# A change to a kernel

A Trainium2 kernel in raw Bass. Each change is traced through the code before it is run; then its result is given, and at the end why.

## The inputs

From the reference program:

~~~python
kernel_name = 'mk_decoder_postln_d1_seqx_r2_1c31dc'
~~~

The reference program's inputs, by name, type and shape:

~~~text
x: float32 [8, 512, 512]
ctx_1024: float32 [8, 512, 512]
L0_attn_qn_w: float32 [512]
L0_attn_qn_b: float32 [512]
L0_attn_q_w: float32 [512, 512]
L0_attn_q_b: float32 [512]
L0_attn_kvn_w: float32 [512]
L0_attn_kvn_b: float32 [512]
L0_attn_kv_w: float32 [512, 1024]
L0_attn_kv_b: float32 [1024]
L0_attn_out_w: float32 [512, 512]
L0_attn_out_b: float32 [512]
L0_attn_ln_w: float32 [32]
L0_attn_ln_b: float32 [32]
L0_attn_rh_w: float32 [512, 1]
L0_attn_rh_b: float32 [1]
L0_xattn_Wq: float32 [512, 512]
L0_xattn_Wk: float32 [512, 512]
L0_xattn_Wv: float32 [512, 512]
L0_ffn_cn_w1: float32 [512, 512]
L0_ffn_cn_b1: float32 [512]
L0_ffn_cn_w2: float32 [512, 256]
L0_ffn_cn_b2: float32 [256]
L0_ffn_cn_w3: float32 [256, 128]
L0_ffn_cn_b3: float32 [128]
L0_ffn_cn_w4: float32 [128, 1]
L0_ffn_cn_b4: float32 [1]
L0_ffn_gc_w1: float32 [512, 256]
L0_ffn_gc_b1: float32 [256]
L0_ffn_gc_w2: float32 [256, 128]
L0_ffn_gc_b2: float32 [128]
L0_ffn_gc_w3: float32 [128, 1]
L0_ffn_gc_b3: float32 [1]
L0_ffn_adaptive_range: float32 [1]
~~~

## The kernel

This version passes the check below. Parts that the changes do not touch are left out, as marked.

~~~python
from contextlib import ExitStack
import numpy as np
import concourse.bass as bass
from concourse import mybir
F32 = mybir.dt.float32
F32R = mybir.dt.float32r
ACT = mybir.ActivationFunctionType
ALU = mybir.AluOpType
AX_X = mybir.AxisListType.X
P = 128
B, S, D = 8, 512, 512
T = S // P
K = D // P
H, HD = 16, 32
# ... lines 15 to 17 left out
EPS = 1e-5
# ... lines 19 to 21 left out
PROJECT_DONE = (4, 8, 9, 10, 12, 14, 15, 16, 16, 16, 16, 16, 16, 16, 16, 16)
# ... lines 23 to 33 left out
ROW = 3 * HD
# ... lines 35 to 45 left out
    def next(self):
        self.n += 1
        return self.base + self.n
# ... lines 49 to 59 left out
        def sem(name):
            return ctx.enter_context(nc.semaphore("r_" + name))
# ... lines 62 to 65 left out
            self.xn = sb("xn", [P, 2, T, D])
# ... lines 67 to 78 left out
        self.x_in, self.c_in = [sem("x_in0"), sem("x_in1")], sem("c_in")
# ... lines 80 to 86 left out
        at = slice(half * K // 2, (half + 1) * K // 2)
# ... lines 88 to 90 left out
def attention_phase(nc, x, x1, w, ctx_in, w_next, ret):
    ctx = ExitStack()
    with ctx:
        def sb(name, shape, dt=F32):
            return ctx.enter_context(nc.sbuf_tensor("a_" + name, shape, dt))
        def sem(name):
            return ctx.enter_context(nc.semaphore("a_" + name))
# ... lines 98 to 121 left out
        minus_half = sb("minus_half", [P, T * HG])
# ... lines 123 to 138 left out
        with nc.sbuf_tensor("a_raw_q", [P, K, G, GQ], F32) as raw_q:
# ... lines 140 to 156 left out
        x_in, xvar_done, xrstd_done = sem("x_in"), sem("xvar_done"), sem("xrstd_done")
# ... lines 158 to 160 left out
        turned, mean_done, centred, squared = sem("turned"), sem("mean_done"), sem("centred"), sem("squared")
# ... lines 162 to 170 left out
        dve_step, pool_step = sem("dve_step"), sem("pool_step")
# ... lines 172 to 185 left out
        def run(unit):
# ... lines 187 to 190 left out
        def _(sp):
            def regroup(U, par):
# ... lines 193 to 195 left out
                for h in range(HG):
                    src = slice(h * HD, (h + 1) * HD)
# ... lines 198 to 200 left out
            def regroup_side(U, par, s):
                c = SIDES[s]
                sp.wait_ge(nTlo_done, 2 * U + s + 1)
                for h in range(HG):
                    src = slice(h * HD, (h + 1) * HD)
# ... lines 206 to 247 left out
        def _(pool):
# ... lines 249 to 259 left out
            def rotate(U, s):
# ... lines 261 to 279 left out
                nc.gpsimd.tensor_tensor(nv[:, :, :, HD // 2:HD], a0, a1, ALU.add).then_inc(turned, 1)
            def wide(a):
                return a.unsqueeze(2).broadcast_to((P, T * HG, HD))
            def centre(U, s):
                c = SIDES[s]
                pool.wait_ge(mean_done, 2 * U + s + 1)
                nc.gpsimd.tensor_tensor(n[:, c], n[:, c], wide(mean[:, c]), ALU.subtract).then_inc(centred, 1)
            def head_norm(U, s):
                c = SIDES[s]
                pool.wait_ge(var_done, 2 * U + s + 1)
                nc.gpsimd.tensor_tensor(rstd[:, c], rstd[:, c], minus_half[:, :], ALU.pow).then_inc(pool_step, 1)
# ... lines 291 to 300 left out
            def add_bias(b, t):
                pool.wait_ge(y_in, 16 * (b + 1))
                nc.gpsimd.tensor_tensor(y[:, t, :], y[:, t, :], out_bias[:, :], ALU.add).then_inc(y_biased, 1)
# ... lines 304 to 340 left out
            nc.gpsimd.tensor_tensor(ret.rstd[:, :], ret.rstd[:, :], minus_half[:, 0:T], ALU.pow).then_inc(ret.xrstd_done, 1)
        @block.vector
        def _(dve):
# ... lines 344 to 351 left out
            def x_stats(b, t):
                if t == 0:
                    dve.wait_ge(x_in, 16 * (b + 1))
# ... lines 355 to 358 left out
            def x_moments(b):
# ... lines 360 to 365 left out
                nc.vector.tensor_scalar(rstd_x[:, :], moments[:, :, 1], 1.0, EPS, ALU.mult, ALU.add).then_inc(xvar_done, 1)
            def x_radius():
                nc.vector.tensor_scalar(per_step[:, :], per_step[:, :], rh_b[:, 0:1], 0.01, ALU.add, ALU.mult).then_inc(dve_step, 1)
# ... lines 369 to 375 left out
                nc.vector.tensor_scalar(eps_next[:, :], per_step[:, :], EPS, None, ALU.mult).then_inc(dve_step, 1)
# ... lines 377 to 384 left out
            def z_low(b, t):
                at = slice(t * P, (t + 1) * P)
                dve.wait_ge(zhi_done, T * b + t + 1)
                nc.vector.tensor_tensor(zT_lo[:, :, at], bank_exp[t % 2][:, :].rearrange("p (k n) -> p k n", k=K),
                                        zT_hi[:, :, at].bitcast(F32), ALU.subtract).then_inc(zlo_done, 1)
            def save_qkv(U, g, t, bank):
                dve.wait_ge(qkv_done, T * U + t + 1)
                if t == 0:
                    if counts(U):
                        dve.wait_ge(turned, 2 * U)
                nc.vector.tensor_tensor(qk[:, t].rearrange("p h i -> p (h i)"), bank[:, 0:2 * GQ],
                                        qkv_bias[:, g, 0:2 * GQ], ALU.add)
                nc.vector.tensor_tensor(v[:, g, t, :], bank[:, 2 * GQ:3 * GQ],
                                        qkv_bias[:, g, 2 * GQ:3 * GQ], ALU.add).then_inc(qkv_saved, 1)
            def head_mean(U, s):
                c = SIDES[s]
                dve.wait_ge(turned, 2 * U + s + 1)
                nc.vector.tensor_reduce(mean[:, c], n[:, c], AX_X, ALU.add).then_inc(dve_step, 1)
                dve.wait_ge(dve_step, steps.next())
                nc.vector.tensor_scalar(mean[:, c], mean[:, c], 1.0 / HD, None, ALU.mult).then_inc(mean_done, 1)
            def head_var(U, s, first_of_batch):
# ... lines 406 to 410 left out
                nc.vector.tensor_reduce(rstd[:, c], turn[:, c, :].rearrange("p (n i) -> p n i", i=HD), AX_X, ALU.add).then_inc(dve_step, 1)
                dve.wait_ge(dve_step, steps.next())
                var = rstd[:, c].rearrange("p (t h) -> p t h", t=T)
                nc.vector.scalar_tensor_tensor(var, var, 1.0 / HD, eps_now[:, :].unsqueeze(2).broadcast_to((P, T, HG)),
                                               ALU.mult, ALU.add).then_inc(var_done, 1)
            def turn_low(U, s, bank):
                c = SIDES[s]
                dve.wait_ge(nThi_done, 2 * U + s + 1)
                nc.vector.tensor_tensor(nT_lo[:, c, :], bank[:, :], nT_hi[:, c, :].bitcast(F32),
                                        ALU.subtract).then_inc(nTlo_done, 1)
# ... lines 421 to 446 left out
            def attn_low(W, g):
                dve.wait_ge(attn_high, W + 1)
                nc.vector.tensor_tensor(attnT_lo[:, g, :], bank_o[:, :], attnT_hi[:, g, :].bitcast(F32),
                                        ALU.subtract).then_inc(attnT_done, 1)
            def add_out(b, t, bank):
                dve.wait_ge(y_biased, T * b + t + 1)
                dve.wait_ge(out_done, T * b + t + 1)
                nc.vector.tensor_tensor(y[:, t, :], bank[:, :], y[:, t, :],
                                        ALU.add).then_inc(y_sum, 1)
            def next_lower(m, half):
                raw, hi, lo = ret.split_part(m, half)
                dve.wait_ge(ret.w_high, SPLITS.index((m, half)) + 1)
                nc.vector.tensor_tensor(lo, raw, hi.bitcast(F32), ALU.subtract).then_inc(ret.w_low, 1)
            def next_stats():
                dve.wait_ge(ret.x_in[0], 16)
# ... lines 462 to 469 left out
                nc.vector.tensor_scalar(ret.rstd[:, :], ret.moments[:, :, 1], 1.0, EPS, ALU.mult, ALU.add).then_inc(ret.xvar_done, 1)
            def next_norm():
                dve.wait_ge(ret.xrstd_done, 1)
                for t in range(T):
                    nc.vector.tensor_scalar(ret.xn[:, 0, t, :], ret.xn[:, 0, t, :], ret.moments[:, t, 0:1], ret.rstd[:, t:t + 1],
                                            ALU.subtract, ALU.mult).then_inc(ret.x_done, 1)
# ... lines 476 to 532 left out
            def rotate(U, s):
# ... lines 534 to 545 left out
                nc.vector.tensor_tensor(nv[:, :, :, 0:HD // 2], a0, a1, ALU.subtract).then_inc(dve_step, 1)
# ... lines 547 to 550 left out
                nc.vector.tensor_tensor(nv[:, :, :, HD // 2:HD], a0, a1, ALU.add).then_inc(turned, 1)
            dve.wait_ge(x_in, 16)
# ... lines 553 to 595 left out
            nc.vector.tensor_tensor(wo_lo[:, :, :], raw_out, wo_hi[:, :, :].bitcast(F32), ALU.subtract).then_inc(out_low, 1)
# ... lines 597 to 623 left out
        def _(act):
            def x_norm(b, t):
# ... lines 626 to 628 left out
                nc.scalar.activation(z[:, t, :], z[:, t, :], ACT.Identity, bias=shift_x[:, t:t + 1],
                                     scale=rstd_x[:, t:t + 1]).then_inc(z_done, 1)
            def z_high(b, t):
# ... lines 632 to 635 left out
                nc.scalar.activation(zT_hi[:, :, at], bank_exp[t % 2][:, :].rearrange("p (k n) -> p k n", k=K),
                                     ACT.Copy).then_inc(zhi_done, 1)
# ... lines 638 to 641 left out
            def turn_high(U, s, bank):
# ... lines 643 to 647 left out
                nc.scalar.activation(nT_hi[:, c, :], bank[:, :], ACT.Copy).then_inc(nThi_done, 1)
            def sum_exps(U, par, i):
# ... lines 650 to 653 left out
                nc.scalar.activation(bank_max[i % NB][:, :], bank_max[i % NB][:, :], ACT.Exp,
                                     bias=neg_max[:, t, ROW + h:ROW + h + 1],
                                     accum_out=sums[:, par, t, h:h + 1]).then_inc(summed, 1)
            def save_inverse(U):
# ... lines 658 to 660 left out
                nc.scalar.activation(inverse[:, :], bank_t[0][:, :], ACT.Copy).then_inc(inverse_saved, 1)
            def save_max(U, par):
                act.wait_ge(maxrow_done, U + 1)
                for h in range(2):
                    nc.scalar.activation(stack[ROW:ROW + HG, par, h, :], bank_max[1][ROW:ROW + HG, :],
                                         ACT.Copy).then_inc(maxrow_saved, 1)
# ... lines 667 to 672 left out
            def attn_hi(W, g):
# ... lines 674 to 676 left out
                nc.scalar.activation(attnT_hi[:, g, :], bank_o[:, :], ACT.Copy).then_inc(attn_high, 1)
            def next_higher(m, half):
                raw, hi, lo = ret.split_part(m, half)
                act.wait_ge(ret.load_w, 16 * 3)
                nc.scalar.activation(hi, raw, ACT.Copy).then_inc(ret.w_high, 1)
# ... lines 682 to 707 left out
            def w_higher(k, c, g0, g1):
                raw = raw_q[:, k, g0:g1] if c == 0 else raw_kv[:, k, c - 1, g0:g1]
                return nc.scalar.activation(w_hi[:, k, g0:g1, c * GQ:(c + 1) * GQ], raw, ACT.Copy,
                                            scale=norm_wb[:, min(c, 1), k:k + 1])
# ... lines 712 to 725 left out
            nc.scalar.activation(wo_hi[:, :, :], raw_out, ACT.Copy).then_inc(out_high, 1)
# ... lines 727 to 741 left out
        def _(pe):
# ... lines 743 to 815 left out
            def project_item(b, g, m):
                U = G * b + g
                t, k = divmod(m, K)
                one = 1 if g == 0 else 2
                if k == 0:
# ... lines 821 to 829 left out
                    else:
                        pe.wait_ge(qkv_saved, T * (U + 3) + t + 1 - one)
# ... lines 832 to 859 left out
            def unit(b, g, left, more):
                U = G * b + g
                for i in range(T * HG):
# ... lines 863 to 865 left out
                    items = list(within(PROJECT_DONE, i)) if left >= 3 else []
# ... lines 867 to 909 left out
            def bias_products(g0, g1):
                for c in range(3):
                    for k in range(K):
                        src = raw_q[:, k, g0:g1] if c == 0 else raw_kv[:, k, c - 1, g0:g1]
# ... lines 914 to 950 left out
            pe.wait_ge(attnT_done, G * B)
# ... lines 952 to 974 left out
class Coupling:
    def __init__(self, nc, ctx):
        def sem(name):
            return ctx.enter_context(nc.semaphore("f_" + name))
# ... lines 979 to 997 left out
        self.x_in, self.split_low, self.last_out = sem("x_in"), sem("split_low"), sem("last_out")
# ... lines 999 to 1007 left out
def retention_phase(nc, x1, ctx_in, x2, w, ret, w_next, cou):
    with ExitStack() as ctx:
        def sb(name, shape, dt=F32):
            return ctx.enter_context(nc.sbuf_tensor("r_" + name, shape, dt))
        def sem(name):
            return ctx.enter_context(nc.semaphore("r_" + name))
        sb("room", [P, (ROOM_W + ROOM_Z + ROOM_STACK) // 4])
        part, xn, cn, stats, moments, rstd = ret.part, ret.xn, ret.cn, ret.stats, ret.moments, ret.rstd
# ... lines 1016 to 1018 left out
        minus_half = sb("minus_half", [P, T])
# ... lines 1020 to 1025 left out
        ystats, ymoments = sb("ystats", [P, T, 6]), sb("ymoments", [P, 2, T, 2])
        yrstd, yshift = sb("yrstd", [P, 2, T]), sb("yshift", [P, 2, T])
# ... lines 1028 to 1034 left out
        x_in, c_in = ret.x_in, ret.c_in
# ... lines 1036 to 1041 left out
        y_done, y_sum, x2_out = sem("y_done"), sem("y_sum"), [sem("x2_out0"), sem("x2_out1")]
        ystats_done, ymoments_done, yvar_done = sem("ystats_done"), sem("ymoments_done"), sem("yvar_done")
        yrstd_done, yshift_done, y_normed = sem("yrstd_done"), sem("yshift_done"), sem("y_normed")
        dve_step, pool_step = sem("dve_step"), sem("pool_step")
# ... lines 1046 to 1048 left out
        def a_batch(do, b, par, nxt=True):
            ages = {"now": (b, par), "next": (b + 1, 1 - par) if nxt else None}
# ... lines 1051 to 1053 left out
        def run(do, tables=lambda: None):
# ... lines 1055 to 1064 left out
        def _(sp):
            def load_in(b, par, pairs):
                if counts(32 * pairs):
                    sp.wait_ge(x2_out[par], 32 * pairs)
                sp.dma_start(xn[:, par], rows(x1, b)).then_inc(x_in[par], 16)
# ... lines 1070 to 1072 left out
            def store(b, par):
                out = rows(x2, b)
                for half in range(2):
                    at = slice(2 * half, 2 * half + 2)
                    sp.wait_ge(y_normed, T * b + 2 * half + 2)
                    sp.dma_start(out[:, at], xn[:, par, at]).then_inc(cou.last_out if b == B - 1 else x2_out[par], 16)
            for dst, src in loads:
                sp.dma_start(dst, src).then_inc(load, 16)
# ... lines 1081 to 1083 left out
            sp.wait_ge(v_done, T * B)
            sp.dma_start(cou.raw1, w_next["cn_w1"].rearrange("(k p) n -> p k n", p=P)).then_inc(cou.load_first, 16)
            sp.dma_start(cou.xn[:, :, :], rows(x2, 0)).then_inc(cou.x_in, 16)
# ... lines 1087 to 1089 left out
            for dst, src in loads_w:
                sp.dma_start(dst, src).then_inc(cou.load, 16)
# ... lines 1092 to 1096 left out
            for dst, src in loads_small:
                sp.dma_start(dst, src).then_inc(cou.load_small, 16)
            store(B - 1, 1)
            sp.wait_ge(cou.load_small, 16 * len(loads_small))
            for par in range(2):
                sp.wait_ge(x2_out[par], 32 * (B // 2 - par))
        @block.gpsimd
        def _(pool):
# ... lines 1105 to 1109 left out
            nc.gpsimd.memset(minus_half[:, :], -0.5).then_inc(pool_step, 1)
            pool.wait_ge(pool_step, steps.next())
            def x_rstd(b, par, _):
                pool.wait_ge(xvar_done, b + 1)
                nc.gpsimd.tensor_tensor(rstd[:, :], rstd[:, :], minus_half[:, :], ALU.pow).then_inc(xrstd_done, 1)
            def rotate(b, par, j):
# ... lines 1116 to 1118 left out
                nc.gpsimd.tensor_tensor(a[:, 2], a[:, 2], a[:, 3], ALU.add).then_inc(turned_kq, 1)
            def out_rstd(b, par, half):
                at = slice(2 * half, 2 * half + 2)
                pool.wait_ge(yvar_done, 2 * b + half + 1)
                nc.gpsimd.tensor_tensor(yrstd[:, par, at], yrstd[:, par, at], minus_half[:, 0:2], ALU.pow).then_inc(yrstd_done, 1)
                pool.wait_ge(yrstd_done, 2 * b + half + 1)
                nc.gpsimd.tensor_tensor(yshift[:, par, at], yshift[:, par, at], yrstd[:, par, at], ALU.mult).then_inc(yshift_done, 1)
# ... lines 1126 to 1130 left out
        def _(dve):
            steps = Steps()
            def x_stats(b, par, _):
                dve.wait_ge(x_in[par], 8 * (b - par) + 16)
# ... lines 1135 to 1142 left out
                nc.vector.tensor_scalar(rstd[:, :], moments[:, :, 1], 1.0, EPS, ALU.mult, ALU.add).then_inc(xvar_done, 1)
            def normalise_x(b, par, half):
                dve.wait_ge(xrstd_done, b + 1)
                for t in (2 * half, 2 * half + 1):
                    nc.vector.tensor_scalar(xn[:, par, t, :], xn[:, par, t, :], moments[:, t, 0:1], rstd[:, t:t + 1],
                                            ALU.subtract, ALU.mult).then_inc(x_done, 1)
            def turned(b, par, arg):
# ... lines 1150 to 1152 left out
                nc.vector.tensor_tensor(inT_lo[:, m, :, at], bank_in[m][t][:, :].rearrange("p (k n) -> p k n", k=K),
                                        inT_hi[:, m, :, at].bitcast(F32), ALU.subtract).then_inc(t_lo, 1)
# ... lines 1155 to 1173 left out
            def v_low(b, par, t):
                dve.wait_ge(v_hi_done, T * b + t + 1)
                nc.vector.tensor_tensor(v_lo[:, t, :], bank_t[t % 2][:, :], v_hi[:, t, :].bitcast(F32),
                                        ALU.subtract).then_inc(v_lo_done, 1)
# ... lines 1178 to 1186 left out
            def scores_low(b, par, mt):
                n = S - mt * P
                dve.wait_ge(s_hi_done, T * b + mt + 1)
                nc.vector.tensor_tensor(s_lo[:, mt, S - n:S], part[:, mt % 2, 0, 0:n],
                                        s_hi[:, mt, S - n:S].bitcast(F32), ALU.subtract).then_inc(s_lo_done, 1)
            def add_out(b, par, t):
                dve.wait_ge(y_done, T * b + t + 1)
                nc.vector.tensor_tensor(xn[:, par, t, :], bank_s[t % 2][:, :], xn[:, par, t, :], ALU.add).then_inc(y_sum, 1)
                dve.wait_ge(y_sum, T * b + t + 1)
                nc.vector.bn_stats(ystats[:, t, :], xn[:, par, t, :]).then_inc(ystats_done, 1)
            def out_moments(b, par, half):
# ... lines 1198 to 1204 left out
                nc.vector.tensor_scalar(yrstd[:, par, at], ymoments[:, par, at, 1], 1.0, EPS, ALU.mult, ALU.add).then_inc(yvar_done, 1)
            def next_lower(b, par, i):
                raw, sign, hi, lo = cou.splits()[i]
                dve.wait_ge(cou.split_high, i + 1)
                nc.vector.scalar_tensor_tensor(lo, raw, sign, hi.bitcast(F32), ALU.mult, ALU.subtract).then_inc(cou.split_low, 1)
            do = {"x_stats": x_stats, "x_norm": normalise_x, "turned": turned, "rotate": multiply, "kq_out": kq_low,
                  "v_out": v_low, "mask": mask_scores, "s_out": scores_low, "add": add_out,
                  "moments": out_moments, "c_split": next_lower}
            run(do, lambda: dve.wait_ge(load, 16 * len(loads)))
        @block.scalar
        def _(act):
            def turned(b, par, arg):
# ... lines 1217 to 1224 left out
                nc.scalar.activation(inT_hi[:, m, :, at], bank_in[m][t][:, :].rearrange("p (k n) -> p k n", k=K),
                                     ACT.Copy).then_inc(t_hi, 1)
# ... lines 1227 to 1234 left out
            def v_high(b, par, t):
                act.wait_ge(v_done, T * b + t + 1)
                if counts(b):
                    act.wait_ge(y_done, T * b)
                nc.scalar.activation(v_hi[:, t, :], bank_t[t % 2][:, :], ACT.Copy).then_inc(v_hi_done, 1)
            def scores_high(b, par, mt):
                n = S - mt * P
                act.wait_ge(s_masked, T * b + mt + 1)
                nc.scalar.activation(s_hi[:, mt, S - n:S], part[:, mt % 2, 0, 0:n], ACT.Copy).then_inc(s_hi_done, 1)
            def normalise_out(b, par, half):
                act.wait_ge(yshift_done, 2 * b + half + 1)
                for t in (2 * half, 2 * half + 1):
                    nc.scalar.activation(xn[:, par, t, :], xn[:, par, t, :], ACT.Identity, bias=yshift[:, par, t:t + 1],
                                         scale=yrstd[:, par, t:t + 1]).then_inc(y_normed, 1)
            def next_higher(b, par, i):
                raw, sign, hi, lo = cou.splits()[i]
                act.wait_ge(cou.load_first, 16)
                nc.scalar.activation(hi, raw, ACT.Copy, scale=sign).then_inc(cou.split_high, 1)
# ... lines 1253 to 1255 left out
        def _(pe):
# ... lines 1257 to 1261 left out
            def turn(b, par, arg):
# ... lines 1263 to 1275 left out
                src = xn[:, par, t] if m == 0 else cn[:, t]
# ... lines 1277 to 1279 left out
            def project_pair(b, par, j):
                m, half = divmod(j, 2)
                src = 1 - m
# ... lines 1283 to 1315 left out
            def weigh(b, par, t):
                at = slice(t * P, (t + 1) * P)
# ... lines 1318 to 1327 left out
                last.then_inc(y_done, 1)
            pe.wait_ge(const_done, 1)
            pe.wait_ge(ret.w_low, len(SPLITS))
            run({"pair": project_pair, "v": project_v, "turn": turn, "scores": scores, "weigh": weigh})
CYCLES = 3
STAGES = [
    ("first", "new", 0), ("l3", "run", 0), ("scale", "old", 0), ("first_out", "new", 0), ("l3_out", "run", 0),
    ("factors", "old", 0), ("first_low", "new", 0), ("first", "new", (1, 0)), ("z", "run", 0), ("first", "new", (1, 1)),
    ("couple", "run", 0), ("first", "new", 2), ("first_out", "new", 1), ("first", "new", 3),
    ("mul", "run", (1, 0)), ("mul", "run", (1, 1)), ("mix", "run", (1, 0)), ("mix", "run", (1, 1)),
    ("mul", "run", (1, 2)), ("mix", "run", (1, 2)), ("mixed", "run", (1, 0)), ("l2", "run", (1, 0)),
    ("mul", "run", (1, 3)), ("mix", "run", (1, 3)), ("mixed", "run", (1, 1)), ("l2", "run", (1, 1)),
    ("mixed", "run", (1, 2)), ("l2", "run", (1, 2)), ("mixed", "run", (1, 3)), ("l2", "run", (1, 3)),
    ("y_scale", "old", 0), ("y_scale", "old", 1), ("first_low", "new", 1), ("y", "old", 0), ("y", "old", 1), ("first_out", "new", 2), ("second", "new", 0),
    ("l2_out", "run", 1), ("y_scale", "old", 2), ("y_scale", "old", 3), ("first_out", "new", 3), ("second_out", "new", 0), ("first_low", "new", 2),
    ("l3", "run", 1), ("twist", "run", 0), ("l3_out", "run", 1), ("second", "new", 1),
    ("twist", "run", 1), ("first_low", "new", 3), ("second_out", "new", 1), ("z", "run", 1), ("gate", "new", 0),
    ("couple", "run", 1),
    ("second", "new", 2), ("gate", "new", 1), ("second", "new", 3),
    ("mul", "run", (2, 0)), ("mul", "run", (2, 1)), ("mix", "run", (2, 0)), ("mix", "run", (2, 1)),
    ("mul", "run", (2, 2)), ("mix", "run", (2, 2)), ("mixed", "run", (2, 0)), ("l2", "run", (2, 0)),
    ("mul", "run", (2, 3)), ("mix", "run", (2, 3)), ("mixed", "run", (2, 1)),
    ("l2", "run", (2, 1)), ("second_out", "new", 2), ("mixed", "run", (2, 2)), ("l2", "run", (2, 2)),
    ("mixed", "run", (2, 3)), ("l2", "run", (2, 3)), ("sums", "run", 0), ("second_out", "new", 3),
    ("y", "old", 2),
# ... lines 1353 to 1361 stand in the diff
            return ctx.enter_context(nc.sbuf_tensor("f_" + name, shape, dt))
        def sem(name):
            return ctx.enter_context(nc.semaphore("f_" + name))
        xT_hi, xT_lo = sb("xT_hi", [P, 2, K, S], F32R), sb("xT_lo", [P, 2, K, S], F32R)
        tw = sb("tw", [P, 2, K, S])
        sb("room", [P, (ROOM_Z + ROOM_STACK) // 4])
        xf, xn, xw, gw1, gw2, gw3 = cou.xf, cou.xn, cou.xw, cou.gw1, cou.gw2, cou.gw3
        w1_hi, w1_lo, w2_hi, w2_lo = cou.w1_hi, cou.w1_lo, cou.w2_hi, cou.w2_lo
        w3_hi, w3_lo, w4_hi, w4_lo = cou.w3_hi, cou.w3_lo, cou.w4_hi, cou.w4_lo
        biases, derived = cou.biases, cou.derived
        ident = sb("ident", [P, P])
        minus_half = sb("minus_half", [P, T])
# ... lines 1374 to 1384 left out
        scale, turned_rows, crossed = sb("scale", [P, 3, T]), sb("turned_rows", [P, 3, T]), sb("crossed", [P, 2, T])
        y = sb("y", [P, T, D])
        ystats, ymoments = sb("ystats", [P, T, 6]), sb("ymoments", [P, T, 2])
        yrstd, yshift = sb("yrstd", [P, T]), sb("yshift", [P, T])
# ... lines 1389 to 1392 left out
        const_done, x_in, xf_in = sem("const_done"), cou.x_in, sem("xf_in")
        twisted = sem("twisted")
        t_done, t_hi, t_lo = sem("t_done"), sem("t_hi"), sem("t_lo")
        first_done, first_hi, first_lo, first_saved = sem("first_done"), sem("first_hi"), sem("first_lo"), sem("first_saved")
        second_done, second_saved = sem("second_done"), sem("second_saved")
        mixed_done, mix_hi, mix_lo = sem("mixed_done"), sem("mix_hi"), sem("mix_lo")
        l2_done, l2_hi, l2_lo = sem("l2_done"), sem("l2_hi"), sem("l2_lo")
        l3_done, l3_hi, l3_lo = sem("l3_done"), sem("l3_hi"), sem("l3_lo")
        z_done, tanh_done, coupled = sem("z_done"), sem("tanh_done"), sem("coupled")
        mean_done, g_done, g_act, base_done = sem("mean_done"), sem("g_done"), sem("g_act"), sem("base_done")
        scale_t, scale_done, y_scaled, yvar_done = sem("scale_t"), sem("scale_done"), sem("y_scaled"), sem("yvar_done")
        yrstd_done, yshift_done, y_done, y_out = sem("yrstd_done"), sem("yshift_done"), sem("y_done"), sem("y_out")
# ... lines 1405 to 1412 stand in the diff
            for name, _, arg in STAGES:
                if name in ("transpose", "turned") and name in do:
                    do[name](0, 0, arg)
            if "split" in do:
                for i in range(K, 9):
# ... lines 1418 to 1424 stand in the diff
                sp.wait_ge(t_done, T * b)
                if b == B - 1:
                    sp.wait_ge(cou.last_out, 32)
                sp.dma_start(xn[:, :, :], rows(x2, b)).then_inc(x_in, 16)
            def load_xf(b):
                if counts(b):
                    sp.wait_ge(yvar_done, b)
                else:
                    sp.wait_ge(cou.split_low, 9)
                sp.dma_start(xf[:, :, :], rows(x2, b)).then_inc(xf_in, 16)
            def store_y(b):
                sp.wait_ge(y_done, T * b + T)
# ... lines 1437 to 1450 stand in the diff
            nc.gpsimd.memset(ident[:, :], 0.0).then_inc(pool_step, 1)
            pool.wait_ge(pool_step, steps.next())
            nc.gpsimd.affine_select(out=ident[:, :], in_=ident[:, :], compare_op=ALU.not_equal, fill=1.0,
                                    base=0, pattern=[[-1, P]], channel_multiplier=1).then_inc(const_done, 1)
# ... lines 1455 to 1460 stand in the diff
        @block.vector
        def _(dve):
            steps = Steps()
            def lower(lo, a, hi):
                return nc.vector.tensor_tensor(lo, a, hi.bitcast(F32), ALU.subtract)
            def moments_of(stats, moments, var, done):
                step = steps.next()
                dve.wait_ge(dve_step, step)
                for t in range(T):
                    last = nc.vector.bn_aggr(moments[:, t, :], stats[:, t, :])
                last.then_inc(dve_step, 1)
                dve.wait_ge(dve_step, steps.next())
                nc.vector.tensor_scalar(var[:, :], moments[:, :, 1], 1.0, EPS, ALU.mult, ALU.add).then_inc(done, 1)
            def turned(b, par, t):
                at = slice(t * P, (t + 1) * P)
# ... lines 1476 to 1481 left out
                nc.vector.tensor_reduce(sums[:, t, :], bank, AX_X, ALU.add)
                lower(xT_lo[:, par, :, at], bank, xT_hi[:, par, :, at]).then_inc(t_lo, 1)
                if t == T - 1:
# ... lines 1485 to 1487 left out
                    nc.vector.tensor_reduce(mean[:, :], sums[:, :, :].rearrange("p t k -> p k t"), AX_X, ALU.add).then_inc(dve_step, 1)
# ... lines 1489 to 1493 left out
            def split(i):
                raw, sign, hi, lo = cou.splits()[i]
                dve.wait_ge(cou.split_high, i + 1)
                nc.vector.scalar_tensor_tensor(lo, raw, sign, hi.bitcast(F32), ALU.mult, ALU.subtract).then_inc(cou.split_low, 1)
            def gate(b, par, step):
                if step == 2:
                    dve.wait_ge(g_act, 3 * b + 3)
                    nc.vector.tensor_scalar(base[:, par:par + 1], gtanh[:, :], derived[:, 3:4], 0.1, ALU.mult, ALU.add).then_inc(base_done, 1)
            multiplied = {}
            def mul(b, par, arg):
# ... lines 1504 to 1515 left out
            def mix(b, par, arg):
# ... lines 1517 to 1524 left out
                nc.vector.tensor_tensor(mixed[:, j, :], at, term[:, j % 2, :], ALU.add).then_inc(mixed_done, 1)
            def twist(b, par, half):
# ... lines 1527 to 1533 left out
                for j in (2 * half, 2 * half + 1):
                    dve.wait_ge(dve_step, multiplied[j])
                    nc.vector.tensor_tensor(tw[:, par, j, :], tw[:, par, j, :], term[:, j % 2, :], ALU.subtract).then_inc(twisted, 1)
# ... lines 1537 to 1547 left out
            def couple(b, par, c):
                dve.wait_ge(tanh_done, CYCLES * b + c + 1)
                if c == 0:
                    dve.wait_ge(base_done, b + 1)
                    nc.vector.tensor_scalar(beta[:, :], coupling[:, :], derived[:, 2:3], base[:, par:par + 1],
                                            ALU.mult, ALU.add).then_inc(coupled, 1)
                    return
                nc.vector.tensor_scalar(coupling[:, :], coupling[:, :], derived[:, 2:3], base[:, par:par + 1], ALU.mult, ALU.add).then_inc(dve_step, 1)
                dve.wait_ge(dve_step, steps.next())
            def add_couplings(b, par, _):
# ... lines 1558 to 1561 left out
                nc.vector.tensor_scalar(alpha[:, :], product, -1.0, 1.0, ALU.mult, ALU.add)
                nc.vector.tensor_tensor(beta[:, :], beta[:, :], coupling[:, :], ALU.add).then_inc(coupled, 1)
# ... lines 1564 to 1567 left out
            def final_factors(b, par, _):
                dve.wait_ge(scale_done, b + 1)
                third, first, second = (turned_rows[:, i, :] for i in range(3))
                nc.vector.tensor_scalar(third, third, derived[:, 2:3], base[:, par:par + 1], ALU.mult, ALU.add).then_inc(dve_step, 1)
                dve.wait_ge(dve_step, steps.next())
                if counts(b):
                    dve.wait_ge(y_scaled, T * b)
                nc.vector.tensor_tensor(crossed[:, 0, :], third, second, ALU.mult)
                nc.vector.tensor_tensor(crossed[:, 1, :], third, first, ALU.mult).then_inc(dve_step, 1)
                dve.wait_ge(dve_step, steps.next())
                nc.vector.scalar_tensor_tensor(scale[:, 0, :], crossed[:, 0, :], -1.0, first, ALU.mult, ALU.add).then_inc(dve_step, 1)
                nc.vector.tensor_tensor(scale[:, 1, :], second, crossed[:, 1, :], ALU.add)
                nc.vector.scalar_tensor_tensor(scale[:, 2, :], second, -1.0, crossed[:, 1, :], ALU.mult, ALU.subtract)
# ... lines 1581 to 1587 stand in the diff
                    last = nc.vector.scalar_tensor_tensor(y[:, t, at], xf[:, t, src * P:(src + 1) * P],
                                                          scale[:, sign, t:t + 1], y[:, t, at], ALU.mult, ALU.add)
                last.then_inc(dve_step, 1)
                dve.wait_ge(dve_step, steps.next())
                last = nc.vector.bn_stats(ystats[:, t, :], y[:, t, :])
                if t == T - 1:
# ... lines 1594 to 1599 stand in the diff
                     "mul": mul, "mix": mix, "mixed": mixed_out, "twist": twist, "l2_out": l2_out, "l3_out": l3_out,
                     "couple": couple, "sums": add_couplings, "scale": take_scale, "factors": final_factors, "y": add_twist,
                     "y_shift": shift_y})
        @block.scalar
        def _(act):
            def turned(b, par, t):
                at = slice(t * P, (t + 1) * P)
                act.wait_ge(t_done, T * b + t + 1)
                if counts(K * (b - 1)):
                    act.wait_ge(second_done, K * (b - 1))
                nc.scalar.activation(xT_hi[:, par, :, at], bank_w[t % 3][:, :].rearrange("p (k n) -> p k n", k=K),
                                     ACT.Copy).then_inc(t_hi, 1)
            def split(i):
                raw, sign, hi, lo = cou.splits()[i]
                act.wait_ge(cou.load, 16 * 3)
                nc.scalar.activation(hi, raw, ACT.Copy, scale=sign).then_inc(cou.split_high, 1)
            def gelu(full, hi, bank, bias):
                nc.scalar.activation(full, bank, ACT.Gelu, bias=biases[:, bias:bias + 1])
                return nc.scalar.activation(hi, bank, ACT.Gelu, bias=biases[:, bias:bias + 1])
            def first_out(b, par, j):
# ... lines 1620 to 1630 left out
                nc.scalar.activation(xw[:, par, j, :], bank[:, :], ACT.Copy).then_inc(first_saved, 1)
            def second_out(b, par, j):
# ... lines 1633 to 1635 left out
                nc.scalar.activation(tw[:, par, j, :], bank_w[(T + K + j) % 3][:, :], ACT.Copy).then_inc(second_saved, 1)
            def gate(b, par, step):
                act.wait_ge(g_done, 3 * b + step + 1)
                if step == 0:
                    for m in range(2):
                        last = nc.scalar.activation(gh[:, m:m + 1], bank_g[:, m:m + 1], ACT.Gelu, bias=biases[:, 7 + m:8 + m])
                elif step == 1:
                    last = nc.scalar.activation(gh[:, 2:3], bank_g[:, 2:3], ACT.Gelu, bias=biases[:, 9:10])
                else:
                    if counts(b):
                        act.wait_ge(base_done, b)
                    last = nc.scalar.activation(gtanh[:, :], bank_g[:, 3:4], ACT.Tanh, bias=derived[:, 1:2], scale=0.5)
                last.then_inc(g_act, 1)
            def mix(b, par, arg):
                c, j = arg
# ... lines 1651 to 1674 left out
            def tanh(b, par, c):
                act.wait_ge(z_done, CYCLES * b + c + 1)
                if c > 0:
                    act.wait_ge(coupled, 2 * b + c)
                elif counts(b):
                    act.wait_ge(scale_t, b)
                nc.scalar.activation(coupling[:, :], bank_z[:, :], ACT.Tanh, bias=derived[:, 0:1], scale=0.5).then_inc(tanh_done, 1)
            def couple(b, par, c):
# ... lines 1683 to 1688 stand in the diff
                    if counts(b):
# ... lines 1690 to 1697 stand in the diff
                     "y_scale": scale_y, "y_norm": y_norm})
        @block.tensor
        def _(pe):
            mm = nc.tensor.matmul
            TWIST = (K + 1, 3, 0, K)
            def three(bank, a_hi, a_lo, b_hi, b_lo, first, last):
                mm(bank, a_hi, b_hi, start=first, stop=False)
                mm(bank, a_lo, b_hi, start=False, stop=False)
                return mm(bank, a_hi, b_lo, start=False, stop=last)
            def transpose(b, par, t):
                pe.wait_ge(x_in, 16 * (b + 1))
# ... lines 1709 to 1712 left out
                for k in range(K):
                    last = nc.tensor.transpose(bank_w[t % 3][:, k * P:(k + 1) * P], xn[:, t, k * P:(k + 1) * P], ident[:, :])
                last.then_inc(t_done, 1)
            def first(b, par, arg):
                j, half = arg if isinstance(arg, tuple) else (arg, None)
# ... lines 1718 to 1722 left out
                at = slice(j * P, (j + 1) * P)
# ... lines 1724 to 1727 left out
            def second(b, par, j):
# ... lines 1729 to 1734 left out
                at = slice(j * P, (j + 1) * P)
# ... lines 1736 to 1809 left out
def xpos_tables():
# ... lines 1811 to 1813 left out
    scale = np.power(base[None, :].astype(np.float64), (pos / f(512.0))[:, None].astype(np.float64)).astype(f)
# ... lines 1815 to 1849 left out
~~~

## The check

Each version is built for the chip and then run in the instruction-level simulator with its race detector on. The run must end, and the outputs must be finite and agree with the reference within bounds. A version can fail by a data race, a semaphore race, a deadlock, NaN or inf, wrong values, a read of memory that it has not written, or a refusal by the build. The simulator fills memory that was never written with NaN and refuses most reads of bytes that still belong to an earlier tile.

## Change 1, to the kernel above

~~~diff
--- before.py
+++ after.py
@@ -1353,9 +1353,15 @@
     ("transpose", "next", 0), ("transpose", "next", 1), ("transpose", "next", 2), ("l2_out", "run", 2), ("y", "old", 3),
     ("l3", "run", 2), ("y_moments", "old", 0), ("l3_out", "run", 2), ("turned", "next", 0), ("turned", "next", 1),
     ("y_shift", "old", 0), ("l2", "new", (0, 0)), ("l2", "new", (0, 1)), ("z", "run", 2), ("transpose", "next", 3),
-    ("turned", "next", 2), ("y_norm", "old", 0), ("y_norm", "old", 1), ("turned", "next", 3), ("tanh", "run", 2),
+    ("turned", "next", 2), ("turned", "next", 3), ("y_norm", "old", 0), ("y_norm", "old", 1), ("tanh", "run", 2),
     ("l2", "new", (0, 2)), ("l2", "new", (0, 3)), ("l2_out", "new", 0), ("gate", "new", 2),
     ("y_norm", "old", 2), ("y_norm", "old", 3)]
+def drain_stages():
+    stages = list(STAGES)
+    for c in (1, 2):
+        mul, mix = stages.index(("mul", "run", (c, 1))), stages.index(("mix", "run", (c, 0)))
+        stages[mul], stages[mix] = stages[mix], stages[mul]
+    return stages
 def coupling_phase(nc, x2, out, cou):
     with ExitStack() as ctx:
         def sb(name, shape, dt=F32):
@@ -1405,8 +1411,8 @@
         scale_ready = sem("scale_ready")
         dve_step, pool_step = sem("dve_step"), sem("pool_step")
         block = ctx.enter_context(nc.Block())
-        def a_pass(do, **ages):
-            for name, age, arg in STAGES:
+        def a_pass(do, stages, **ages):
+            for name, age, arg in stages:
                 if ages.get(age) is not None and name in do:
                     do[name](*ages[age], arg)
         def run_all(do):
@@ -1418,7 +1424,7 @@
                     do["split"](i)
             for b in range(B + 2):
                 at = {"new": b, "next": b + 1, "run": b - 1, "old": b - 2}
-                a_pass(do, **{age: (n, n % 2) for age, n in at.items() if 0 <= n < B})
+                a_pass(do, drain_stages() if b == B else STAGES, **{age: (n, n % 2) for age, n in at.items() if 0 <= n < B})
         @block.sync
         def _(sp):
             def load_x(b):
@@ -1437,14 +1443,16 @@
                 sp.dma_start(rows(out, b), y[:, :, :]).then_inc(y_out, 16)
             load_x(1)
             for b in range(B + 2):
-                if b >= 2:
+                if 2 <= b <= B:
                     load_xf(b - 2)
                 if b >= 3:
                     store_y(b - 3)
                 if b + 2 < B:
                     load_x(b + 2)
-            store_y(B - 1)
-            sp.wait_ge(y_out, 16 * B)
+            for t in range(T):
+                sp.wait_ge(y_done, T * (B - 1) + t + 1 + (t == T - 1))
+                sp.dma_start(out[B - 1, t * P:(t + 1) * P, :], y[:, t, :]).then_inc(y_out, 16)
+            sp.wait_ge(y_out, 16 * (B - 1) + 16 * T)
         @block.gpsimd
         def _(pool):
             steps = Steps()
@@ -1455,6 +1463,14 @@
             nc.gpsimd.memset(minus_half[:, :], -0.5).then_inc(pool_step, 1)
             pool.wait_ge(pool_step, steps.next())
             def y_moments(b, par, _):
+                if b == B - 1:
+                    for t in range(T):
+                        one = slice(t, t + 1)
+                        pool.wait_ge(yvar_done, b + t + 1)
+                        nc.gpsimd.tensor_tensor(yrstd[:, one], yrstd[:, one], minus_half[:, one], ALU.pow).then_inc(yrstd_done, 1)
+                        pool.wait_ge(yrstd_done, b + t + 1)
+                        nc.gpsimd.tensor_tensor(yshift[:, one], yshift[:, one], yrstd[:, one], ALU.mult).then_inc(yshift_done, 1)
+                    return
                 pool.wait_ge(yvar_done, b + 1)
                 nc.gpsimd.tensor_tensor(yrstd[:, :], yrstd[:, :], minus_half[:, :], ALU.pow).then_inc(yrstd_done, 1)
             run_all({"y_moments": y_moments})
@@ -1581,7 +1597,24 @@
                 dve.wait_ge(dve_step, steps.next())
                 nc.vector.tensor_scalar(scale[:, 0, :], scale[:, 0, :], 1.0, None, ALU.add).then_inc(scale_ready, 1)
                 dve.wait_ge(scale_ready, b + 1)
+            def last_rows(b, t):
+                one = slice(t, t + 1)
+                dve.wait_ge(y_scaled, T * b + t + 1)
+                nc.vector.scalar_tensor_tensor(y[:, t, :], xn[:, t, :], scale[:, 0, one], y[:, t, :], ALU.mult,
+                                               ALU.add).then_inc(dve_step, 1)
+                dve.wait_ge(dve_step, steps.next())
+                nc.vector.bn_stats(ystats[:, t, :], y[:, t, :]).then_inc(dve_step, 1)
+                dve.wait_ge(dve_step, steps.next())
+                nc.vector.bn_aggr(ymoments[:, t, :], ystats[:, t, :]).then_inc(dve_step, 1)
+                dve.wait_ge(dve_step, steps.next())
+                if t == 0:
+                    dve.wait_ge(y_done, T * b)
+                nc.vector.tensor_scalar(yshift[:, one], ymoments[:, t, 0:1], -1.0, None, ALU.mult)
+                nc.vector.tensor_scalar(yrstd[:, one], ymoments[:, t, 1:2], 1.0, EPS, ALU.mult, ALU.add).then_inc(yvar_done, 1)
             def add_twist(b, par, t):
+                if b == B - 1:
+                    last_rows(b, t)
+                    return
                 dve.wait_ge(y_scaled, T * b + t + 1)
                 for q, (src, sign) in enumerate(((2, 1), (3, 2), (0, 2), (1, 1))):
                     at = slice(q * P, (q + 1) * P)
@@ -1594,6 +1627,12 @@
                     last.then_inc(dve_step, 1)
                     moments_of(ystats, ymoments, yrstd, yvar_done)
             def shift_y(b, par, _):
+                if b == B - 1:
+                    half = slice(D // 2, D)
+                    dve.wait_ge(yshift_done, b + T)
+                    nc.vector.tensor_scalar(y[:, T - 1, half], y[:, T - 1, half], ymoments[:, T - 1, 0:1], yrstd[:, T - 1:T],
+                                            ALU.subtract, ALU.mult).then_inc(y_done, 1)
+                    return
                 dve.wait_ge(yrstd_done, b + 1)
                 nc.vector.scalar_tensor_tensor(yshift[:, :], ymoments[:, :, 0], -1.0, yrstd[:, :], ALU.mult, ALU.mult).then_inc(yshift_done, 1)
             run_all({"split": split, "turned": turned, "first_low": first_low, "gate": gate,
@@ -1683,6 +1722,16 @@
                 if c < 2:
                     tanh(b, par, c)
             def scale_y(b, par, t):
+                if b == B - 1:
+                    if t == 0:
+                        act.wait_ge(scale_ready, b + 1)
+                        act.wait_ge(x_in, 16 * B)
+                        act.wait_ge(y_out, 16 * b)
+                    for q, (src, sign) in enumerate(((2, 1), (3, 2), (0, 2), (1, 1))):
+                        last = nc.scalar.activation(y[:, t, q * P:(q + 1) * P], xn[:, t, src * P:(src + 1) * P], ACT.Copy,
+                                                    scale=scale[:, sign, t:t + 1])
+                    last.then_inc(y_scaled, 1)
+                    return
                 if t == 0:
                     act.wait_ge(scale_ready, b + 1)
                     act.wait_ge(xf_in, 16 * (b + 1))
@@ -1690,8 +1739,9 @@
                         act.wait_ge(y_out, 16 * b)
                 nc.scalar.activation(y[:, t, :], xf[:, t, :], ACT.Copy, scale=scale[:, 0, t:t + 1]).then_inc(y_scaled, 1)
             def y_norm(b, par, t):
-                act.wait_ge(yshift_done, b + 1)
-                nc.scalar.activation(y[:, t, :], y[:, t, :], ACT.Identity, bias=yshift[:, t:t + 1],
+                act.wait_ge(yshift_done, b + 1 + (t if b == B - 1 else 0))
+                at = slice(0, D // 2 if b == B - 1 and t == T - 1 else D)
+                nc.scalar.activation(y[:, t, at], y[:, t, at], ACT.Identity, bias=yshift[:, t:t + 1],
                                      scale=yrstd[:, t:t + 1]).then_inc(y_done, 1)
             run_all({"split": split, "turned": turned, "first_out": first_out, "second_out": second_out,
                      "gate": gate, "mix": mix, "l2_out": l2_out, "l3_out": l3_out, "couple": couple, "tanh": tanh,
~~~

### Trace

1. The hunks, in order.
   - STAGES: `("turned","next",3)` moves ahead of `y_norm` 0 and 1. `drain_stages` swaps `mul (c,1)` with `mix (c,0)` for c = 1, 2.
   - `a_pass` takes a stage list. Pass b == 8 uses the drain list.
   - SP: `load_xf` only for 2 <= b <= 8. The last store becomes four DMAs gated by `y_done`, with a final `y_out` wait.
   - Pool `y_moments`: per-row path for batch 7 (`yrstd`, `yshift`, `yvar_done`, `yrstd_done`, `yshift_done`).
   - DVE: `last_rows` (`xn`, `scale`, `y`, `ystats`, `ymoments`) and a half-row normalise in `shift_y` that increments `y_done`.
   - ACT: `scale_y` for batch 7 builds the twisted terms from `xn`. `y_norm` gets per-row waits and a half width at t = 3.

2. Stage move. Can `turned` 3 before `y_norm` deadlock? ACT `turned` waits `t_done >= T*b+4`. The PE entry `transpose next 3` precedes it in the list, and its bank `bank_w[0]` was read by `turned` 0, also earlier. The printed part of the chain needs no `y_norm` of the same pass. The prologue picks only `transpose` and `turned`, whose relative order is unchanged.

3. Drain list at b = 8. DVE goes from mul0, mul1, mix0, mix1 to mul0, mix0, mul1, mix1. ACT has `mix` but no `mul`, so its order stays. The bodies of DVE `mul` and `mix` are left out. The name `multiplied` shows a recorded step per j, and `term[:, j % 2, :]` gives j = 0 and 1 separate slots, so producers still precede consumers.

4. Does batch 7 have its input without `xf`? `load_x` runs for 1 and then 2..7. Together with the retention phase's load of batch 0 that makes 8 increments of 16, equal to `act.wait_ge(x_in, 16 * B)` = 128. No later `load_x` overwrites `xn`, so `xn` holds batch 7 in pass 9. `load_xf` covers batches 0..6, and `xf_in` reaches 112, the value batch 6 waits for. DVE reads `xn` after `y_scaled >= 29`, which follows ACT's `x_in` wait.

5. Values. ACT writes `y` quarter q = x[src]*scale[sign]; DVE adds x*scale0. The old order was x*scale0 first, then the same (src, sign) pairs, so the sum is the same. `scale_ready >= 8` follows all three scale rows. Writing `y` waits `y_out >= 112`, the full completion of stores 0..6, and SP issues `store_y(6)` in trip b = 9. No cycle, since that store needs `y_done >= 28` from pass 8.

6. `last_rows` on DVE. Each dependent pair has a `dve_step` wait: combine, then `bn_stats`, then `bn_aggr`. `yshift` and `yrstd` of batch 6 are read by ACT's `y_norm`; `dve.wait_ge(y_done, 28)` at t = 0 orders all rows. Increments for batch 7 cannot meet that 28: ACT row 0 needs `yshift_done >= 8`, which needs `yvar_done >= 8`, issued after this wait. Operands are SBUF with [P,1] scalars, all legal.

7. Pool, b = 7. Waits on `yvar_done` are 8, 9, 10, 11; DVE gives 7 for earlier batches, then one per row. `yrstd_done` likewise 8..11. `yshift_done` gets its first 7 from DVE and then four from Pool; Pool's first follows DVE's seventh through `yvar_done`. The `yshift` write directly before the incrementing `yrstd` write has no semaphore of its own. ScalarE and VectorE queues are strict FIFO, and the unsignalled write precedes a signalled one that reads other bytes, on a pipe the Trainium skill describes as emptying between ops unless the next is not held. Pool then does a pow before reading `yshift`. The exposure is small.

8. The normalisation arithmetic. ACT: y*rstd + (-mean*rstd). DVE half: (y - mean)*rstd. Both agree. At t = 3, ACT writes columns 0..255 and DVE 256..511, disjoint.

9. Who increments `y_done` in batch 7? ACT does after each of rows 0..3, four increments, from 28. DVE does in `shift_y`: `.then_inc(y_done, 1)`. The total is 33. SP waits for 29, 30, 31, 33.
   The last value needs all five, so row 3 is safe by itself.

10. Are 29, 30 and 31 safe? Is the DVE increment ordered after ACT's row 2? DVE's only gate is `dve.wait_ge(yshift_done, b + T)` = 11, meaning Pool has finished all four rows of `yshift`. ACT's rows need 8, 9, 10 and 11 of the same semaphore. Pool reaching 11 depends on DVE `last_rows(3)`, which depends on `y_scaled >= 32`, ACT's fourth `scale_y`. Nothing in that chain requires an ACT `y_norm`.

11. A legal schedule: ACT is slow after `scale_y(3)`; Pool reaches 11; DVE finishes its half and `y_done` becomes 29. SP's wait for 29 passes and the DMA reads `y[:, 0, :]` before ACT has normalised row 0. Similarly ACT rows 0, 1 plus DVE make 31, and SP stores row 2 while ACT may still be writing it. Does SP order anything back? SP only waits on `y_done`; DVE never waits on SP or on these ACT increments. So the waits 29..31 can be met by different increments from two unordered engines.

12. Does timing hide it? DVE's `last_rows(3)` has several dependent ops after row 2, so ACT probably completes rows 0..2 first and the values would likely be right. The ordering is still absent, and a detector that checks which increments can meet a wait sees it on any schedule.

13. Final stores. `out[B-1, t*P:(t+1)*P, :]` matches `y[:, t]` if `rows` maps s = t*128+p; the slices `t * P` of the transposes use the same map, though `rows` itself is unprinted. `y_out` ends at 112 + 64 = 176 = 16*7 + 16*4.

14. Weighing. Buffers, arithmetic and the other counters close. The one open fault is `y_done` fed by ACT and DVE with no order between them while SP waits for intermediate values. The same gap is also a potential data race on `y[:, 0..2]`, but with likely timing the ambiguous wait should be reported first. The forecast is a semaphore race.

Verdict before the run: it fails with a semaphore race (chance of passing: 17 in 100).

### Result

The version failed with a semaphore race.

~~~text
SemaphoreRace: DVE (I-20220) increments semaphore 237:f_y_done from 31 to 32 and is not ordered after SP (I-18608)'s wait for it >= 29, which can be met by Activation (I-21438) (incremented it to 29) and also by this update: on hardware the wait may pass after either.
~~~

## Trying a fix

Steps 9 to 11 found it: the DVE increment in `shift_y`, here `y_done` 31 to 32, can help meet SP's wait for 29. It must follow ACT's row 2 increment. A wait for 31 in `shift_y` supplies that, keeping the halves split and needing no new semaphore.

~~~diff
--- before.py
+++ after.py
@@ -1631,4 +1631,5 @@
                     half = slice(D // 2, D)
                     dve.wait_ge(yshift_done, b + T)
+                    dve.wait_ge(y_done, T * b + T - 1)
                     nc.vector.tensor_scalar(y[:, T - 1, half], y[:, T - 1, half], ymoments[:, T - 1, 0:1], yrstd[:, T - 1:T],
                                             ALU.subtract, ALU.mult).then_inc(y_done, 1)
~~~

DVE's increment now follows the three ACT increments that bring `y_done` to 31, so it is ordered after everything that SP's waits for 29, 30 and 31 count; 33 still needs all five. ACT's rows 0 to 2 need only Pool's `yshift_done`, so the new wait closes no cycle. The remaining risk is a hidden second fault, such as the unsignalled `yshift` write before `yrstd`, but unchanged code such as `crossed` uses that pattern. Chance of passing: 90 in 100.

The patched version passed the check.

The run confirms that the check accepts DVE's increment once it follows ACT's third for batch 7; the patched version was not run on a chip. The patch cures the fault with more order than the data need: DVE's half row touches none of rows 0 to 2, yet can no longer overlap their `y_norm`.

## Why change 1 failed

An intermediate count names finished work only if no unordered increment can stand in for a counted one. An increment outside the count is safe when ordered after the wait or after the increments counted. Before the change, the printed `y_done` increments were ACT's alone, and `store_y` waited for the batch's full total.

A chip could be harmed: the Trainium skill's architecture overview says engines run in parallel and meet only through semaphores, and the message says the hardware wait may pass after either. No run shown produced stale rows in the output, and timing likely hides them.

The trace in hindsight. The forecast before the run was right, and steps 9 to 11 decided it. Step 12 guessed that ACT would finish rows 0 to 2 first; the message's "from 31 to 32" agrees.

Step 10 is false as worded: "Nothing in that chain requires an ACT `y_norm`". `last_rows` at t = 0 has `dve.wait_ge(y_done, T * b)`, that is 28, so batch 6's four `y_norm` calls are required; none of batch 7's is, and the conclusion stands.

Step 3 rested on left-out `mul` and `mix` bodies, step 13 on the unprinted `rows`. The patched version keeps both, and also step 7's unsignalled `yshift` write, so the check accepts them.

To carry over. When a change adds a second engine's increment to a counter whose intermediate values gate other work, check for every such wait that does not count the increment that it is ordered after the wait or after the increments that the wait counts; without that order, where the increments are equal as here, it can stand in for a counted one, while a wait for the full total still identifies what has finished.
